# A change to a kernel

A Trainium2 kernel in Tile. Each change is traced through the code before it is run; then its result is given, and at the end why.

## The inputs

From the reference program:

~~~python
kernel_name = 'mk_perceiver_d1_seqx_r2_e246e9'
~~~

The reference program's inputs, by name, type and shape:

~~~text
x: float32 [8, 64, 512]
ctx_1024: float32 [8, 1601, 512]
L0_xattn_Wq: float32 [512, 512]
L0_xattn_bq: float32 [512]
L0_xattn_Wk: float32 [512, 512]
L0_xattn_bk: float32 [512]
L0_xattn_Wv: float32 [512, 512]
L0_xattn_bv: float32 [512]
L0_xattn_Wo: float32 [512, 512]
L0_xattn_bo: float32 [512]
L0_attn_Wk: float32 [512, 64]
L0_attn_Wv: float32 [512, 64]
L0_attn_Wq: float32 [8, 512, 64]
L0_attn_Wp: float32 [512, 512]
L0_attn_bp: float32 [512]
L0_ffn_rW: float32 [512, 8]
L0_ffn_rb: float32 [8]
L0_ffn_W1: float32 [8, 512, 2048]
L0_ffn_b1: float32 [8, 2048]
L0_ffn_W2: float32 [8, 2048, 512]
L0_ffn_b2: float32 [8, 512]
L0_ffn_sW1: float32 [2, 512, 2048]
L0_ffn_sb1: float32 [2, 2048]
L0_ffn_sW2: float32 [2, 2048, 512]
L0_ffn_sb2: float32 [2, 512]
~~~

## The kernel

This version passes the check below. Parts that the changes do not touch are left out, as marked.

~~~python
from contextlib import ExitStack, nullcontext
import numpy as np
import concourse.bass as bass
import concourse.tile as tile
from concourse import mybir
from concourse.masks import make_identity
from concourse._compat import with_exitstack
F32 = mybir.dt.float32
U32 = mybir.dt.uint32
I32 = mybir.dt.int32
AF = mybir.ActivationFunctionType
ALU = mybir.AluOpType
AX = mybir.AxisListType
PSUM = bass.MemoryType.PSUM
P = 128
B, SQ, E = 8, 64, 512
SKV = 1601
NT = B * SQ
NTT = NT // P
NC = E // P
H1, HD1 = 16, 32
NG = H1 // 4
# ... lines 23 to 27 left out
NHC = HID // P
NQ = 4
QW = HID // NQ
QC = NHC // NQ
EPS = 1e-5
NEG = -1e30
SEC = 512
NSEC = SKV // SEC
TAIL = SKV - NSEC * SEC
HF = SEC // 2
# ... lines 38 to 42 left out
class Plan:
    def __init__(self):
        self.units, self.others, self.now = [], [], 0.0
    def add(self, length, fn):
        self.units.append((self.now, fn))
        self.now += length
    def at(self, time, fn):
        self.others.append((time, len(self.others), fn))
    def emit(self):
        todo = sorted(self.others, key=lambda o: o[:2])
        for time, fn in self.units:
            while todo and todo[0][0] <= time:
                todo.pop(0)[2]()
# ... lines 56 to 58 left out
class InOrder:
    def __init__(self, tc, engine):
        self.tc, self.engine, self.last = tc, engine, None
    def bind(self):
        self.last = False
    def __getattr__(self, name):
        def ask(*args, **kw):
            with self.tc.issue_after(self.last.ins) if self.last else nullcontext():
                ins = getattr(self.engine, name)(*args, **kw)
            if self.last is not None:
                self.last = ins
            return ins
        return ask
@with_exitstack
def perceiver_kernel(
    ctx: ExitStack,
    tc: tile.TileContext,
    x, ctxT, wqT, wkT, wvT, woT, bq, bk, bv, bo,
# ... lines 77 to 79 left out
):
    nc = tc.nc
    act = InOrder(tc, nc.scalar)
    def pool(name, bufs, **kw):
        return ctx.enter_context(tc.tile_pool(name=name, bufs=bufs, **kw))
    const = pool("const", 1)
    big = pool("big", 1)
    w8p = pool("w8", 14)
    atp = pool("at", 5)
    npp = pool("np", 7)
    snp = pool("sn", 2)
    tlp = pool("tl", 2)
# ... lines 92 to 100 left out
    dram = pool("slots", 1, space=bass.MemoryType.DRAM)
    def w8(name):
        return w8p.tile([P, NC, 512], F32, tag="w8", name=name)
    def at4(name):
        return atp.tile([P, 1024], F32, tag="at", name=name)
    def np2(name):
        return npp.tile([P, 512], F32, tag="np", name=name)
    def sd(name):
        return sdp.tile([P, 512], F32, tag="sd", name=name)
    def psa(name):
        return ps_a.tile([P, 512], F32, tag="a", name=name)
    psx = psa
    def tiles(n):
        return [(t, min(P, n - t * P)) for t in range((n + P - 1) // P)]
    secs = [(b, k) for b in range(B) for k in range(NSEC)]
    def load_w(src, name, eng=None, chunks=1):
        t = w8(name)
        k = NC // chunks
        for c in range(0, NC, k):
            (eng or nc.sync).dma_start(
                out=t[:, c : c + k, :],
                in_=src[c * P : (c + k) * P, :].rearrange("(c p) f -> p c f", p=P),
            )
        return t
    cxs = {}
    def load_cx(i, chunks=1):
        b, k = secs[i]
        cxs[i] = w8("cx")
        n = NC // chunks
        for c in range(0, NC, n):
            nc.sync.dma_start(
                out=cxs[i][:, c : c + n, :],
                in_=ctxT[b, c * P : (c + n) * P, k * SEC : (k + 1) * SEC].rearrange(
# ... lines 134 to 139 stand in the diff
        for f in range(0, 512, n):
            nc.sync.dma_start(
                out=cxs[0][:, c, f : f + n], in_=ctxT[0, c * P : (c + 1) * P, f : f + n]
            )
            nc.scalar.dma_start(
                out=wk[:, c, f : f + n], in_=wkT[c * P : (c + 1) * P, f : f + n]
            )
    def bias_cols(src, n, name):
        t = const.tile([P, n], F32, name=name)
        nc.gpsimd.dma_start(out=t, in_=src)
        return t
    def bias_row(src, n, name):
        t = const.tile([P, n], F32, name=name)
# ... lines 153 to 158 stand in the diff
        nc.sync.dma_start(out=res[:, tt, :], in_=x[tt * P : (tt + 1) * P, :])
    wq = load_w(wqT, "wq", nc.scalar)
    bq_t = bias_cols(bq, NC, "bq_t")
    bo_t = sd("bo_t")
    def load_small(src, name):
        t = const.tile([P, NC, src.shape[1]], F32, name=name)
        nc.gpsimd.dma_start(out=t, in_=src.rearrange("(c p) f -> p c f", p=P))
        return t
    ident = const.tile([P, P], F32, name="ident")
    make_identity(nc, ident)
    eps_t = const.tile([P, 1], F32, name="eps_t")
    nc.vector.memset(eps_t, EPS)
    one_t = const.tile([P, 1], F32, name="one_t")
    nc.vector.memset(one_t, 1.0)
    ones = const.tile([P, P], F32, name="ones")
    nc.vector.memset(ones, 1.0)
    ps = psa("ps_one")
    for _ in range(9):
        nc.tensor.matmul(ps[:, :P], ones, ones, start=True, stop=True)
    qT = big.tile([P, NG, NT], F32, name="qT")
    mask = const.tile([P, 1, SQ], F32, name="mask")
    nc.gpsimd.memset(mask, 0.0)
    for j in range(2):
        m = mask[j * SQ : (j + 1) * SQ, 0, :]
        nc.gpsimd.affine_select(
            out=m, in_=m, compare_op=ALU.is_ge, fill=NEG, base=0,
# ... lines 185 to 201 left out
    xs = dram.tile([ROWS, E], F32, name="xs")
    ys_d = dram.tile([TOT + 1, E], F32, name="ys_d")
    yo_d = dram.tile([P + 1, E], F32, name="yo_d")
    xn_d = dram.tile([NTT, P, E], F32, name="xn_d")
    def clear():
        zero = np2("zero")
        nc.gpsimd.memset(zero, 0.0)
        clear.done = nc.gpsimd.dma_start(
            out=xs.rearrange("(n p) e -> p n e", p=P),
            in_=zero.rearrange("p (o e) -> p o e", o=1).to_broadcast([P, ROWS // P, E]),
# ... lines 212 to 214 left out
    class Norm:
# ... lines 216 to 222 left out
        def factors(self):
            self.rs = lnp.tile([P, 1], F32, name="ln_rs")
            act.activation(self.rs, self.mv[:, 1:2], AF.Sqrt, bias=eps_t)
            nc.vector.reciprocal(self.rs, self.rs)
            self.nb = lnp.tile([P, 1], F32, name="ln_nb")
            nc.vector.scalar_tensor_tensor(
                self.nb, self.mv[:, 0:1], -1.0, self.rs, ALU.mult, ALU.mult
            )
        def apply(self, xn):
            act.activation(
                xn, res[:, self.tt, :], AF.Identity, bias=self.nb, scale=self.rs
            )
    def transposed(dst, xn):
        pt = psx("pt").rearrange("p (c t) -> p c t", c=NC)
        for c in range(NC):
            nc.tensor.transpose(pt[:, c, :], xn[:, c * P : (c + 1) * P], ident)
        act.copy(dst, pt)
    def cols(t):
        return t.rearrange("p (c t) -> p c t", c=NC)
    plan = Plan()
    FULL = 3.43
    PROD = FULL / 2
    kTs, vs, attn = {}, {}, {}
    wkp, wvp = {}, {}
    def weight_parts(w, name):
        parts = {"a11": w[:, 0:2, 0:256], "a12": w[:, 2:4, 0:256],
                 "a21": w[:, 0:2, 256:512], "a22": w[:, 2:4, 256:512]}
        t = w8(name).rearrange("p k (c f) -> p k c f", c=2)
        for k in range(4):
            parts[f"s{k + 1}"] = t[:, k]
        for d, a, b, op in (("s1", "a21", "a22", ALU.add), ("s2", "s1", "a11", ALU.subtract),
# ... lines 254 to 264 stand in the diff
            t = w8("tx").rearrange("p k (c s) -> p k c s", c=2)
            tparts[i] = right_parts(cx) | {f"t{n + 1}": t[:, n] for n in range(4)}
        d, a, b = RIGHT[k]
        p = tparts[i]
        context_part.last = nc.gpsimd.tensor_tensor(p[d], p[a], p[b], ALU.subtract)
    ORDER = (("A", "a11", "b11"), ("C", "a12", "b21"), ("A", "s2", "t2"), ("B", "s1", "t1"),
             ("A", "s3", "t3"), ("B", "s4", "b22"), ("A", "a22", "t4"))
    def multiply(ps, w, x, keys, first=True, last=True):
        for k in range(ps.shape[1]):
            for c in range(2):
                l, r = (w, x) if keys else (x, w)
                nc.tensor.matmul(
                    ps[:, k, :], l[:, c, k * P : (k + 1) * P], r[:, c, :],
# ... lines 278 to 284 stand in the diff
            if not keys or half is None:
                if scale is None:
                    act.copy(dst, src)
                else:
                    act.activation(dst, src, AF.Copy, scale=scale)
                return
            for k in range(2):
                g = 2 * half + k
                act.activation(
                    dst[:, k], src[:, k], AF.Identity, bias=bias[:, g : g + 1],
                    scale=1.0 if scale is None else scale,
                )
        def join(dst, ps):
            if scale is None:
                nc.vector.tensor_tensor(dst, ps, dst, ALU.add)
            else:
                products.join = nc.vector.scalar_tensor_tensor(
                    dst, ps, scale, dst, ALU.mult, ALU.add
                )
# ... lines 304 to 321 stand in the diff
                join(st[0, 0], ps)
            elif n == 2:
                copy(st[0, 1], ps, 0)
# ... lines 325 to 331 stand in the diff
                join(st[0, 1], ps)
            else:
                copy(st[1, 0], ps, 1)
        return [lambda n=n: unit(n) for n in range(len(ORDER))]
    def first_keys():
        kTs[0] = w8("kT")
        ps = [psa("ps_k0") for _ in range(NG)]
        for c in range(NC):
            n = 256 if c == 0 else 512
            for f in range(0, 512, n):
                for g in range(NG):
                    nc.tensor.matmul(
                        ps[g][:, f : f + n], wk[:, c, g * P : (g + 1) * P],
                        cxs[0][:, c, f : f + n],
                        start=c == 0 and f == 0, stop=c == NC - 1, skip_group_check=True,
                    )
        for g in range(NG):
            act.activation(kTs[0][:, g, :], ps[g], AF.Identity, bias=bk_t[:, g : g + 1])
    def plain_values(cx, dst, w):
        ps = psa("ps_v0")
        for c in range(NC):
# ... lines 353 to 408 stand in the diff
            return tails[b, "k"], tails.get((b, "v")), TAIL
        i, k = b * NSEC + t // (SEC // P), t % (SEC // P)
        v = vs[i][:, k, :] if i in vs else None
        return kTs[i][:, :, k * P : (k + 1) * P], v, P
    def first_rows(tt):
        if tt == 0:
            first_rows.x = w8("xnT0")
        xn = sd("xn0")
        norm = Norm(tt)
        norm.stats()
        norm.factors()
        norm.apply(xn)
        transposed(first_rows.x[:, :, tt * P : (tt + 1) * P], xn)
        cxs["q"] = first_rows.x
    def add_bo(tt):
        with tc.issue_after(context_part.last.ins):
            nc.gpsimd.tensor_add(res[:, tt, :], res[:, tt, :], bo_t)
    wqp = {}
    Q_SCALE = float(1.0 / np.sqrt(HD1))
    def weigh_bq():
        nc.vector.tensor_scalar_mul(bqs_t, bq_t, Q_SCALE)
    bqs_t = const.tile([P, NC], F32, name="bqs_t")
    totals = {}
    parts = {}
    UNITS = [range(t, min(t + 2, per)) for t in range(0, per, 2)]
    def width(u):
        return len(UNITS[u]) * NG * SQ
    def score(b, u):
        n = len(UNITS[u])
        ps = parts[b, u] = [
            psa("ps_s")[:, : width(u)].rearrange("p (k g q) -> p k g q", k=n, g=NG)
            for _ in range(4)
        ]
        for k, t in enumerate(UNITS[u]):
            kT, _, w = tile_of(b, t)
            halves = [slice(0, w)] if w % 64 else [slice(o, o + 64) for o in range(0, w, 64)]
            for g in range(NG):
                for j in range(4):
                    rows = slice(32 * j, 32 * j + 32)
                    for h in halves:
                        nc.tensor.matmul(
                            ps[j][h, k, g, :], kT[rows, g, h], qT[rows, g, b * SQ : (b + 1) * SQ],
                            start=True, stop=True, skip_group_check=True,
                        )
    def convert(b, u, j):
        w, n, k = tile_of(b, UNITS[u][0])[2], width(u), len(UNITS[u])
        r = j // 2
        if j % 2 == 0:
            attn[b, u, r] = at4("at")
        at = attn[b, u, r]
        pos = at[:w, (j % 2) * n : (j % 2 + 1) * n]
        ps = parts[b, u][j][:w].rearrange("p k g q -> p (k g q)")
        neg = np2("neg")[:w, :n]
        act.activation(neg, ps, AF.Relu, scale=-1.0)
        act.activation(pos, ps, AF.Relu)
        act.activation(neg, neg, AF.Identity, bias=one_t[:w])
# ... lines 465 to 468 left out
        if u == 0 and r == 0:
            totals[b] = totp.tile([P, 2, 2, NG * SQ], F32, name="tot")
        tot = totals[b][:w, r]
        at = at[:w, : 2 * n].rearrange("p (j k c) -> p j k c", j=2, k=k)
        if u == 0:
            nc.gpsimd.tensor_add(tot, at[:, :, 0], at[:, :, 1])
        else:
            for i in range(k):
                nc.gpsimd.tensor_add(tot, tot, at[:, :, i])
    accs = {}
    def weigh(b, u):
        n = len(UNITS[u])
        if u == 0:
            accs[b] = ps_o.tile([P, NG, SQ], F32, tag="o", name="ps_o")
        at = [
            attn.pop((b, u, r))[:, : 2 * width(u)].rearrange(
                "p (j k g q) -> p j k g q", j=2, k=n, g=NG
# ... lines 486 to 488 left out
        for k, t in enumerate(UNITS[u]):
            _, v, w = tile_of(b, t)
            for g in range(NG):
                for j in range(4):
                    nc.tensor.matmul(
                        accs[b][32 * j : 32 * j + 32, g, :],
                        v[:w, (4 * g + j) * 32 : (4 * g + j + 1) * 32],
                        at[j // 2][:w, j % 2, k, g, :],
                        start=t == 0 and g == 0, stop=t == per - 1, skip_group_check=True,
                    )
        if u == len(UNITS) - 1:
            acc = accs.pop(b)
            accs[b] = accp.tile([P, NG, SQ], F32, name="o_sb")
            act.copy(accs[b], acc)
    ctT = {}
    recs = {}
    def sums(b):
        ps = psx("ps_sum")[:, : 4 * SQ]
        a = totals.pop(b)
        for j in range(4):
            nc.tensor.matmul(
                ps[32 * j : 32 * j + 32], ones[:, 0:32], a[:, j // 2, j % 2, :],
                start=True, stop=True, skip_group_check=True,
            )
        recs[b] = accp.tile([P, NG, SQ], F32, name="rec")
        act.copy(recs[b], ps.rearrange("p (g q) -> p g q", g=NG))
        sums.last = nc.vector.reciprocal(recs[b], recs[b])
    def finish(b):
        rec = recs.pop(b)
        if b % 2 == 0:
            ctT[b // 2] = sd("ctT")
        dst = cols(ctT[b // 2])[:, :, (b % 2) * SQ : (b % 2 + 1) * SQ]
        nc.gpsimd.tensor_mul(rec, accs.pop(b), rec)
        nc.gpsimd.tensor_tensor(
            dst, rec, bv_t.rearrange("p (g o) -> p g o", o=1).to_broadcast([P, NG, SQ]), ALU.add,
# ... lines 524 to 528 left out
    def chain(tt):
        st = {}
        halves = [slice(bb * SQ, (bb + 1) * SQ) for bb in range(2)]
        def project():
            ps = psx("ps_wo")
            c, wo = cols(ctT.pop(tt)), st.pop("wo")
            for g in range(NG):
                nc.tensor.matmul(ps, c[:, g, :], wo[:, g, :], start=g == 0, stop=g == NG - 1)
# ... lines 537 to 541 left out
        def apply():
# ... lines 543 to 553 left out
            st["wq"] = load_w(aWq, "awq")
        def turn():
            st["x"] = cols(sd("xnT_a"))
            transposed(st["x"], st.pop("xn"))
        def keys():
            ps = psx("ps_akv")[:, :P]
            wkv = st.pop("wkv")
            for k in range(2):
                cols_k = slice(k * HD2, (k + 1) * HD2)
                for c in range(NC):
                    for half in halves:
                        l, r = wkv[:, c, cols_k], st["x"][:, c, half]
                        if k:
                            l, r = r, l
                        nc.tensor.matmul(
                            ps[half, cols_k], l, r, start=c == 0, stop=c == NC - 1,
                            skip_group_check=True,
                        )
            st["kv"] = qhp.tile([P, P], F32, name="akv")
            act.copy(st["kv"], ps)
        def queries():
            ps = psx("ps_aq").rearrange("p (h q) -> p h q", h=H2)
            wq = st.pop("wq")
            for h in range(H2):
                for c in range(NC):
                    for half in halves:
                        nc.tensor.matmul(
                            ps[half, h, :], wq[:, c, h * HD2 : (h + 1) * HD2],
                            st["x"][:, c, half], start=c == 0, stop=c == NC - 1,
                            skip_group_check=True,
                        )
            st["qh"] = qhp.tile([P, H2, SQ], F32, name="aqh")
            act.mul(st["qh"], ps, float(E ** -0.5))
            st["wp"] = load_w(aWp, "awp")
        def scores():
            shape = [P, 2 * NP2, SQ]
            ps = [
                psx("ps_as")[:, : NP2 * SQ].rearrange("p (n s) -> p n s", s=SQ) for _ in halves
            ]
            for p in range(NP2):
                for bb, half in enumerate(halves):
                    nc.tensor.matmul(
# ... lines 596 to 598 left out
                        start=True, stop=True, skip_group_check=True,
# ... lines 600 to 608 left out
            nc.vector.tensor_tensor(s, s, mx.to_broadcast(shape), ALU.subtract)
# ... lines 610 to 617 left out
        def flip():
            pt = cols(psx("pt_s"))
            for p in range(NP2):
                for bb, half in enumerate(halves):
                    nc.tensor.matmul(
                        pt[half, p, :], st["s"][:, bb * NP2 + p, :], ident,
                        start=True, stop=True, skip_group_check=True,
                    )
            st["aT"] = sd("aT")
            act.copy(st["aT"], pt.rearrange("p a r -> p (a r)"))
        def values():
            po = psx("po_a")
            aT = st.pop("aT")
            for half in halves:
                nc.tensor.matmul(
                    po[half], st["kv"][half, HD2:], aT[half],
                    start=True, stop=True, skip_group_check=True,
                )
            po = po.rearrange("p (a j q) -> p a j q", a=NP2, j=2)
            st["oT"] = cols(sd("oT"))
            for half in halves:
                for j in range(2):
                    act.copy(
                        st["oT"][j * HD2 : (j + 1) * HD2, :, half], po[half, :, j, :]
                    )
        def output():
            ps = psx("ps_ap")
            o, wp = st.pop("oT"), st.pop("wp")
# ... lines 646 to 655 left out
        def rows():
            if tt == 0:
                shared_x["x"] = w8("xnT")
            transposed(shared_x["x"][:, :, tt * P : (tt + 1) * P], xns[tt])
            if tt < NTT - 1:
                xns.pop(tt)
# ... lines 662 to 672 left out
        return [start], [
            (project, 2), (factors, 2), (apply, 2), (turn, 0.5), (keys, 1), (queries, 1),
            (scores, 1), (exps, 2), (flip, 2), (values, 1),
            (output, 1), (factors, 2), (apply2, 2), (rows, 0.5), (gate, 1),
        ]
    def load_quarter(which, a, bb, e, q):
        if which == 0:
            w1t = w8("w1t")
# ... lines 681 to 687 left out
        w2t = w8("w2t")
        load_quarter.last = nc.sync.dma_start(
# ... lines 690 to 693 left out
    def room(n, name):
        if n == NC * 512:
            return w8(name).rearrange("p k f -> p (k f)")
        return at4(name) if n == 1024 else np2(name)[:, :n]
    class Halves:
# ... lines 699 to 701 left out
        def start(self):
            self.x = right_parts(self.source(), self.n)
            t = room(4 * self.n, "xt").rearrange("p (k c s) -> p k c s", k=4, c=2)
            self.x |= {f"t{n + 1}": t[:, n] for n in range(4)}
            for d, a, b in RIGHT:
                nc.vector.tensor_tensor(self.x[d], self.x[a], self.x[b], ALU.subtract)
        def load(self, k, q):
            self.w[k, q] = weight_parts(self.weights(k, q), f"sw{k}")
        def hidden(self, q):
            st = {}
            hf = self.n // 2
            def gelu(f, r, src=None):
                for k in range(2):
                    nc.scalar.activation(
                        st[f, r][:, k], (st[f, r] if src is None else src)[:, k], AF.Gelu,
                        bias=self.bias(q * QC + 2 * f + k),
                    )
            def join(f, r, ps):
                self.joined = nc.vector.tensor_tensor(st[f, r], ps, st[f, r], ALU.add)
                gelu(f, r)
            def unit(n):
                bank, a, b = ORDER[n]
                if n == 0:
                    h = self.h[q] = room(4 * self.n, "hq").rearrange("p (k s) -> p k s", k=4)
                    for f in range(2):
                        for r in range(2):
                            st[f, r] = h[:, 2 * f : 2 * f + 2, r * hf : (r + 1) * hf]
                fresh = bank not in st
                if fresh:
                    st[bank] = psa("ps_hh")[:, : 2 * hf].rearrange("p (k n) -> p k n", k=2)
                ps = st[bank]
                multiply(ps, self.w[0, q][a], self.x[b], True, first=fresh)
                if n in (0, 2, 3):
                    nc.scalar.copy(st[{0: (0, 0), 2: (0, 1), 3: (1, 1)}[n]], ps)
                elif n == 6:
                    gelu(1, 0, ps)
                else:
                    join(*{1: (0, 0), 4: (1, 1), 5: (0, 1)}[n], ps)
            return [lambda n=n: unit(n) for n in range(len(ORDER))]
        def combine(self, qs):
# ... lines 742 to 744 left out
            for k, q in enumerate(qs):
                p = self.right[q] = right_parts(self.h[q], self.n)
                t = pair()
                p |= {"t1": t[:, 0], "t2": t[:, 1], "t3": p["b12"], "t4": t4[:, k]}
            with tc.issue_after(self.joined.ins):
                for part in (RIGHT[:2], RIGHT[2:]):
                    for q in qs:
                        p = self.right[q]
                        for d, a, b in part:
                            nc.vector.tensor_tensor(p[d], p[a], p[b], ALU.subtract)
        def rows(self, i):
# ... lines 756 to 758 left out
            def unit(n):
                bank, a, b = ORDER[n]
                fresh = bank not in st
                if fresh:
                    st[bank] = psa("ps_hr")[:, : tt * 256].rearrange("p (k n) -> p k n", k=tt)
                ps = st[bank]
                if n == 0:
                    self.combine(qs)
                for q in qs:
                    multiply(
                        ps, self.w[1, q][a], self.right[q][b], False,
                        first=fresh and q == qs[0], last=q == qs[-1],
# ... lines 771 to 774 left out
        def units(self):
            todo = []
            for i, qs in enumerate(self.passes):
                first = [self.hidden(q) for q in qs]
                if self.n == SEC:
# ... lines 780 to 782 left out
                def begin(i=i, qs=qs, fn=first[0]):
                    with tc.issue_after(self.joined.ins) if i else nullcontext():
# ... lines 785 to 789 left out
                todo += [begin] + first[1:] + self.rows(i)
            return todo
    class SharedHalves(Halves):
        def __init__(self, e, qs, t0=0, n=SEC, store=False):
# ... lines 794 to 799 left out
        def bias(self, hc):
            return b1_t[:, self.e, hc : hc + 1]
        def put(self, i, n, f, r, ps):
            tt = self.n // 2 // P
            fs = slice(f * 256, (f + 1) * 256)
            y = res[:, self.t0 + r * tt : self.t0 + (r + 1) * tt, fs]
            for k in ((0, 1) if self.store and n == len(ORDER) - 1 else (slice(0, tt),)):
# ... lines 807 to 811 left out
            if n < NTT:
                with tc.issue_after(added.ins):
                    for j in range(2):
                        join_answer(back.pop((n, j)), n, j)
            for f, r, at_n in ((0, 0, 3), (1, 1, 4), (0, 1, 5), (1, 0, 6)):
                if n == at_n:
                    for k, queue in enumerate((nc.sync, nc.scalar)):
                        tt = 2 * r + k
                        fs = slice(f * 256, (f + 1) * 256)
# ... lines 821 to 824 left out
    def banks(n):
        return [psa("y") for k in range(n)]
    def first_load(k, q):
        w0[k, q] = load_quarter(k, sW1, sW2, 0, q)
    def first_hidden(hc):
        q, r = hc // QC, hc % QC
        if r == 0:
            h0[q] = w8("hTq")
        ps = psa("ps_h0")
        for c in range(NC):
            nc.tensor.matmul(
                ps[:, :N0], w0[0, q][:, c, r * P : (r + 1) * P], shared_x["x"][:, c, :N0],
                start=c == 0, stop=c == NC - 1,
            )
        act.activation(h0[q][:, r, :N0], ps[:, :N0], AF.Gelu, bias=b1_t[:, 0, hc : hc + 1])
    def first_second(hc):
        q, r = hc // QC, hc % QC
        if hc == 0:
            y0.extend(banks(NTT - 1))
        for tt in range(NTT - 1):
            y = y0[tt]
            nc.tensor.matmul(
                y, h0[q][:, r, tt * P : (tt + 1) * P], w0[1, q][:, r, :],
                start=hc == 0, stop=hc == N1 - 1,
            )
            if hc == N1 - 1:
                nc.vector.scalar_tensor_tensor(
                    res[:, tt, :], y, 1.0 / NSH, res[:, tt, :], ALU.mult, ALU.add
                )
    SPT = SEC // P
    tiles_in = [(b, t) for b in range(B) for t in range(per)]
    there = {}
    for i, (b, k) in enumerate(secs):
# ... lines 858 to 877 stand in the diff
                plan.add(PROD, u)
            for u in products("q", True, wqp, qT, Q_SCALE, bqs_t):
                plan.add(PROD, u)
            asked = plan.now
            for n in range(4):
                plan.at(asked - 9.0 + 1.5 * n, lambda n=n: context_part(0, n))
            for u in values0[2:]:
                plan.add(PROD, u)
            for tt in range(NTT):
                plan.at(plan.now + 4.0 * tt, lambda tt=tt: add_bo(tt))
            plan.add(0.0, act.bind)
        else:
            for u in products(i, True):
                plan.add(PROD, u)
            there[i] = plan.now
            for u in products(i, False):
                plan.add(PROD, u)
        last = len(plan.units)
        if i + 1 < len(secs):
            start = plan.now - 14 * PROD
            if i == 0:
                plan.at(0.1, lambda: load_cx(1))
                for n in range(4):
                    plan.at(plan.now - 8.0 + 2.0 * n, lambda n=n: context_part(1, n))
            else:
                plan.at(start + 0.1, lambda i=i: load_cx(i + 1))
# ... lines 904 to 913 stand in the diff
    nu = len(UNITS)
    place = [b * per + UNITS[u][0] for b, u in units]
    lag = max(
        there[b * NSEC + UNITS[u][-1] // SPT] - n * step
        for (b, u), n in zip(units, place) if u < nu - 1
    ) + 1.5
    lag = max(lag, 8 * FULL - 2 * step)
    when = [max(lag + n * step, asked + 1.0 + 0.8 * n * step) for n in place]
    wide = [len(UNITS[u]) for _, u in units]
    weighed = [t + (n + 1.5) * step for t, n in zip(when, wide)]
    weighed[-1] = when[-1] + 11.0
    def begin(u):
        score(*units[u])
        convert(*units[u], 0)
    for u, time in enumerate(when):
        plan.at(weighed[u], lambda u=u: weigh(*units[u]))
        plan.at(time, lambda u=u: begin(u))
        for j in range(1, 4):
# ... lines 932 to 937 stand in the diff
            b = 2 * tt + bb
            last = (b + 1) * nu - 1
            done = weighed[last]
            plan.at(min(when[last] + 2.4 * step, done), lambda b=b: sums(b))
            plan.at(done + 1.0, lambda b=b: finish(b))
        pre, steps = chain(tt)
        for fn in pre:
            plan.at(done - 10.0, fn)
        time = done + 1.0
        for fn, wide in steps:
            time += gap * (wide if tt < NTT - 1 else min(wide, 1))
            if fn in asks and tt < NTT - 1:
                time = min(t for t in when if t >= time - 8.0) + 6.0
            plan.at(time, fn)
    plan.at(end - 40.0, lambda: first_load(0, 0))
    plan.at(end - 20.0, lambda: first_load(0, 1))
    order = [("h", hc) for hc in range(QC)]
    for hc in range(QC, N1):
        order += [("h", hc), ("y", hc - QC)]
    order += [("y", hc) for hc in range(N1 - QC, N1)]
    loads = [(1, 0), (1, 1)]
    for k, (kind, hc) in enumerate(order):
        if k % 4 == 0 and k // 4 < len(loads):
            plan.add(0.0, lambda a=loads[k // 4]: first_load(*a))
        if kind == "h":
            plan.add(FULL * N0 / 512, lambda hc=hc: first_hidden(hc))
        else:
            plan.add(FULL * N0 / 512, lambda hc=hc: first_second(hc))
    REST = range(NQ // 2, NQ)
    for e in range(NSH):
        blk = SharedHalves(e, REST, 0, 2 * P)
        if e == 0:
            def fetch(blk=blk):
                with tc.issue_after(sums.last.ins):
# ... lines 972 to 974 left out
            plan.at(weighed[-1] + 1.5, fetch)
        plan.add(0.0, blk.start)
        for k, u in enumerate(blk.units()):
            plan.add(PROD / 2 if k < 2 * len(ORDER) else PROD, u)
# ... lines 979 to 1004 left out
    def probabilities(top):
        nc.vector.tensor_tensor(
            pr, top[:, :, 0:2], top[:, :, 0:1].to_broadcast([P, NTT, 2]), ALU.subtract
# ... lines 1008 to 1022 left out
    def route():
# ... lines 1024 to 1027 left out
        before = gp.tile([P, NTT + 1, NEXP], F32, name="before")
# ... lines 1029 to 1035 left out
        nc.vector.scalar_tensor_tensor(key, count, float(NEXP), iota, ALU.mult, ALU.subtract)
# ... lines 1037 to 1054 left out
        nc.vector.tensor_tensor(over, cnt_k, cap_t, ALU.subtract)
# ... lines 1056 to 1064 left out
        nc.vector.scalar_tensor_tensor(
            far_k, upto[:, 0:NEXP], float(P), cap_t, ALU.mult, ALU.subtract
# ... lines 1067 to 1100 left out
        for tt in range(NTT):
            for j in range(2):
# ... lines 1103 to 1107 left out
                for other in puts:
                    tc.declare_no_dep(put.ins, other.ins, reason="rows of different slots")
                whole(put, [clear.done], "the zeroes come first")
                puts.append(put)
    def weigh_biases():
# ... lines 1113 to 1116 left out
        for tt in range(NTT):
            nc.tensor.transpose(pw[:NE, tt, :], wt[:, tt, :], ident)
# ... lines 1119 to 1123 left out
    def whole(ins, others, reason):
        sync = mybir.DependencyInfo(mybir.DependencyClass.Sync, mybir.DependencyReason.DATA)
        for other in others:
            tc.add_manual_dep(ins.ins, other.ins.name, sync, reason=reason)
    def add_bias(tt):
        wT, b2_t = second_biases
        ps = psx("ps_b2")
# ... lines 1131 to 1135 left out
    class Shared:
# ... lines 1137 to 1147 left out
        def bias(self, hc):
            return b1_t[:, self.e, hc : hc + 1]
        def second(self, hc, hT):
            first, last = hc == self.hcs[0], hc == self.hcs[-1]
# ... lines 1152 to 1154 left out
            for k, tt in enumerate(self.tts):
                y = self.y[k]
                nc.tensor.matmul(
                    y, hT[:, k * P : (k + 1) * P], w2t[:, hc % QC, :], start=first, stop=last
                )
                if last:
# ... lines 1161 to 1165 left out
    class Routed:
        def __init__(self, e, r0, n, dst, o0):
            self.e, self.r0, self.n, self.dst, self.o0 = e, r0, n, dst, o0
# ... lines 1169 to 1173 left out
        def known(self):
            if self.b1e is None:
                if callable(self.e):
# ... lines 1177 to 1187 left out
        def start(self):
            self.x = at4("xgT").rearrange("p (c n) -> p c n", c=NC)
            for s, w in self.parts:
                xg = sd("xg")
                got = nc.gpsimd.dma_start(out=xg[:w], in_=self.source(s, w))
                if isinstance(self.r0, int):
                    whole(got, puts, "rows of all slots")
                pt = cols(psx("pt_x"))
                for c in range(NC):
                    nc.tensor.transpose(pt[:, c, :w], xg[:w, c * P : (c + 1) * P], ident[:w, :w])
                nc.vector.tensor_copy(self.x[:, :, s : s + w], pt[:, :, :w])
            self.x = self.x[:, :, : self.n]
        def bias(self, hc):
            return self.b1e[:, 0, hc : hc + 1]
        def answer(self, s, w, src):
            yo = sd("yo")
            nc.vector.tensor_copy(yo[:w], src)
            nc.gpsimd.dma_start(out=self.dst[self.o0 + s : self.o0 + s + w, :], in_=yo[:w])
        def second(self, hc, hT):
            first, last = hc == 0, hc == NHC - 1
# ... lines 1208 to 1210 left out
            if self.whole:
                for k, (s, w) in enumerate(self.parts):
                    nc.tensor.matmul(
                        self.y[k], hT[:, s : s + w], w2t, start=first, stop=last
                    )
                    if last:
# ... lines 1217 to 1219 left out
            for d in range(NC):
                nc.tensor.matmul(
                    y[d // 2][:, d % 2, :], w2t[:, d * P : (d + 1) * P], hT[:, : self.n],
                    start=first and d % 2 == 0, stop=last, skip_group_check=True,
                )
            if last:
                self.yT = at4("yT")[:, : NC * self.n].rearrange("p (c n) -> p c n", c=NC)
# ... lines 1227 to 1229 left out
        def turn(self):
            for s, w in self.parts:
                pt = ps_o.tile([P, NC, P], F32, tag="o", name="pt_y")
                for d in range(NC):
                    nc.tensor.transpose(pt[:w, d, :], self.yT[:, d, s : s + w], ident)
                self.answer(s, w, pt[:w].rearrange("p c d -> p (c d)"))
    class RoutedHalves(Halves):
# ... lines 1237 to 1242 left out
        def weights(self, k, q):
            with tc.issue_after(load_quarter.last.ins):
                self.of.known()
            return load_quarter(k, W1, W2, self.of.e, q)
        def bias(self, hc):
            return self.of.bias(hc)
        def put(self, i, n, f, r, ps):
            if i == 0 and n == 0:
                self.y = [sd("yo") for _ in range(2)]
# ... lines 1252 to 1256 left out
            if i == len(self.passes) - 1 and n >= 5:
                o = self.of.o0 + r * P
                nc.gpsimd.dma_start(out=self.of.dst[o : o + P, :], in_=self.y[r])
    later = []
    def run(blocks, at=None):
        pending = None
        for n, blk in enumerate(blocks):
            if isinstance(blk, Halves):
                if n == 0:
                    blk.start()
                units = blk.units()
                for k, fn in enumerate(units):
# ... lines 1269 to 1272 left out
                    if at and (n, k) in at:
                        at[n, k]()
                    if k == 3:
                        while later:
                            later.pop(0)()
                    if k == len(units) - 3 and n + 1 < len(blocks):
                        blocks[n + 1].start()
                continue
            for k, hc in enumerate(blk.hcs):
# ... lines 1282 to 1285 left out
                ph = psa("ps_h")
# ... lines 1287 to 1291 left out
                hT = np2("hT")
                nc.scalar.activation(hT[:, : blk.n], ph[:, : blk.n], AF.Gelu, bias=blk.bias(hc))
# ... lines 1294 to 1296 left out
                if at and (n, k) in at:
                    at[n, k]()
                if k == 3:
                    while later:
                        later.pop(0)()
# ... lines 1302 to 1305 left out
        while later:
            later.pop(0)()
# ... lines 1308 to 1312 left out
    def gather(src, idx, tt, j):
        g = sd("g") if j else np2("g")
# ... lines 1315 to 1324 left out
    def gather_all():
# ... lines 1326 to 1328 left out
        with tc.issue_after(asked.ins):
# ... lines 1330 to 1341 left out
    run(
# ... lines 1343 to 1351 left out
        at={
            (0, 0): routing,
            (3, 6): lambda: probabilities(tops.pop()),
# ... lines 1355 to 1373 left out
        nc.vector.tensor_single_scalar(ix, left, float(P), op=ALU.is_lt)
# ... lines 1375 to 1383 left out
def kernel(**inputs):
# ... lines 1385 to 1390 left out
    arrays = {
        "x": a["x"].reshape(NT, E),
        "ctxT": a["ctx_1024"].transpose(0, 2, 1),
# ... lines 1394 to 1403 left out
        "aWq": a["L0_attn_Wq"].transpose(1, 0, 2).reshape(E, H2 * HD2),
# ... lines 1405 to 1427 left out
    args.append(nc.dram_tensor("out_dram", (NT, E), F32, kind="ExternalOutput").ap())
# ... lines 1429 to 1431 left out
    return r.results[0]["out_dram"].reshape(B, SQ, E)
~~~

## The check

Each version is built for the chip and then run in the instruction-level simulator with its race detector on. The run must end, and the outputs must be finite and agree with the reference within bounds. A version can fail by a data race, a semaphore race, a deadlock, NaN or inf, wrong values, a read of memory that it has not written, or a refusal by the build. The simulator fills memory that was never written with NaN and refuses most reads of bytes that still belong to an earlier tile. Tile gives a tile its slot at its first write; tiles of one tag take their slots in the order in which the code first writes them, while other ready work may be reordered; a deadlock over slots is found when the kernel is built.

## Change 1, to the kernel above

~~~diff
--- before.py
+++ after.py
@@ -134,6 +134,22 @@
                     "(c p) s -> p c s", p=P
                 ),
             )
+    def right_parts(x, n=SEC):
+        return {"b11": x[:, 0:2, 0 : n // 2], "b12": x[:, 0:2, n // 2 : n],
+                "b21": x[:, 2:4, 0 : n // 2], "b22": x[:, 2:4, n // 2 : n]}
+    ROUND = TAIL - 1
+    NQB = B // 2
+    def load_tails(h):
+        t = w8("cxt")
+        cxs["t", h] = t[:, :, 0:256]
+        for k in range(NQB):
+            nc.sync.dma_start(
+                out=t[:, :, k * ROUND : (k + 1) * ROUND],
+                in_=ctxT[h * NQB + k, :, NSEC * SEC : SKV - 1].rearrange("(c p) s -> p c s", p=P),
+            )
+        tparts["t", h] = right_parts(t, 256) | {
+            f"t{n + 1}": t[:, n, 256:512].rearrange("p (c s) -> p c s", c=2) for n in range(4)
+        }
     cxs[0], wk = w8("cx"), w8("wk")
     for c in range(NC):
         n = 256 if c == 0 else 512
@@ -153,6 +169,8 @@
         nc.gpsimd.dma_start(out=t, in_=src.partition_broadcast(P))
         return t
     bk_t = bias_cols(bk, NC, "bk_t")
+    tparts = {}
+    load_tails(0)
     wv = load_w(wvT, "wv", nc.scalar)
     res = big.tile([P, NTT, E], F32, name="res")
     for tt in range(NTT):
@@ -254,11 +272,7 @@
                             ("s3", "a11", "a21", ALU.subtract), ("s4", "a12", "s2", ALU.subtract)):
             nc.vector.tensor_tensor(parts[d], parts[a], parts[b], op)
         return parts
-    def right_parts(x, n=SEC):
-        return {"b11": x[:, 0:2, 0 : n // 2], "b12": x[:, 0:2, n // 2 : n],
-                "b21": x[:, 2:4, 0 : n // 2], "b22": x[:, 2:4, n // 2 : n]}
     RIGHT = (("t1", "b12", "b11"), ("t2", "b22", "t1"), ("t3", "b22", "b12"), ("t4", "b21", "t2"))
-    tparts = {}
     def context_part(i, k):
         if k == 0:
             cx = cxs[i]
@@ -278,7 +292,7 @@
                     start=first and k == 0 and c == 0, stop=last and c == 1,
                     skip_group_check=True,
                 )
-    def products(i, keys, w=None, dst=None, scale=None, bias=bk_t):
+    def products(i, keys, w=None, dst=None, scale=None, bias=bk_t, hf=HF, fit=lambda ps: ps):
         st = {}
         w = (wkp if keys else wvp) if w is None else w
         def copy(dst, src, half):
@@ -304,18 +318,26 @@
         def unit(n):
             bank, a, b = ORDER[n]
             if n == 0:
-                t = dst
+                t = dst() if callable(dst) else dst
                 if t is None:
                     t = (kTs if keys else vs)[i] = w8("kT" if keys else "v")
+                kt = hf // P
                 for f in range(2):
                     for r in range(2):
-                        st[f, r] = t[:, 2 * f : 2 * f + 2, r * HF : (r + 1) * HF] if keys else \
-                            t[:, 2 * r : 2 * r + 2, f * 256 : (f + 1) * 256]
+                        if not keys:
+                            st[f, r] = t[:, kt * r : kt * r + kt, f * 256 : (f + 1) * 256]
+                        elif hf == HF:
+                            st[f, r] = t[:, 2 * f : 2 * f + 2, r * HF : (r + 1) * HF]
+                        else:
+                            st[f, r] = t[:, 2 * f : 2 * f + 2, 2 * r : 2 * r + 2, 0:ROUND]
             fresh = bank not in st
             if fresh:
-                st[bank] = psa("ps_k" if keys else "ps_v").rearrange("p (k n) -> p k n", k=2)
+                st[bank] = psa("ps_k" if keys else "ps_v")[:, : 2 * hf].rearrange(
+                    "p (k n) -> p k n", n=hf if keys else 256
+                )
             ps = st[bank]
             multiply(ps, w[a], tparts[i][b], keys, first=fresh)
+            ps = fit(ps)
             if n == 0:
                 copy(st[0, 0], ps, 0)
             elif n == 1:
@@ -325,7 +347,10 @@
             elif n == 3:
                 copy(st[1, 1], ps, None)
             elif n == 4:
-                u3 = snp.tile([P, 2, 256], F32, tag="sn", name="u3")
+                u3 = snp.tile([P, 512], F32, tag="sn", name="u3")[:, : 2 * hf].rearrange(
+                    "p (k n) -> p k n", n=hf if keys else 256
+                )
+                u3 = fit(u3)
                 copy(u3, ps, 1)
                 nc.gpsimd.tensor_add(st[1, 1], st[1, 1], u3)
             elif n == 5:
@@ -353,56 +378,78 @@
             nc.tensor.matmul(ps[:w], cx[:, c, :], wv[:, c, :], start=c == 0, stop=c == NC - 1)
         act.copy(dst, ps[:w])
     tails = {}
-    ROUND = TAIL - 1
-    odd_x = const.tile([P, NC, B], F32, name="odd_x")
+    odd_x = const.tile([P, NC, 32], F32, name="odd_x")
+    nc.vector.memset(odd_x, 0.0)
     for c in range(NC):
         nc.gpsimd.dma_start(
-            out=odd_x[:, c, :],
+            out=odd_x[:, c, 0:B],
             in_=ctxT[:, c * P : (c + 1) * P, SKV - 1 : SKV].rearrange("b p s -> p (b s)"),
         )
-    odd_v = const.tile([B, E], F32, name="odd_v")
+    odd_k = const.tile([P, NG, B], F32, name="odd_k")
+    vt_d = dram.tile([B, TAIL, E], F32, name="vt_d")
     nc.gpsimd.dma_start(out=bo_t, in_=bo.partition_broadcast(P))
     bv_t = bias_cols(bv, NC, "bv_t")
     rb_t = bias_row(rb, NEXP, "rb_t")
     rw_t = load_small(rW, "rw_t")
     b1_t = const.tile([P, NSH, NHC], F32, name="b1_t")
     nc.gpsimd.dma_start(out=b1_t, in_=sb1)
-    def load_tail(b):
-        cx = tails[b, "x"] = tlp.tile([P, NC, 2 * TAIL], F32, name="cxt", bufs=1)
-        for k in range(2):
-            nc.sync.dma_start(
-                out=cx[:, :, k * ROUND : (k + 1) * ROUND],
-                in_=ctxT[b + k, :, NSEC * SEC : SKV - 1].rearrange("(c p) s -> p c s", p=P),
-            )
-        nc.gpsimd.tensor_copy(cx[:, :, 2 * ROUND :], odd_x[:, :, b : b + 2])
-    def tail_keys(b):
-        kT = tlp.tile([P, NG, 2, TAIL], F32, name="kTt")
-        cx = tails[b, "x"]
+    def odd_rows():
+        ps = psa("ps_odd")
+        for c in range(NC):
+            for j in range(4):
+                w = (wk, wv)[j // 2]
+                nc.tensor.matmul(
+                    ps[32 * j : 32 * j + 32, 0:256], odd_x[:, c, :],
+                    w[:, c, (j % 2) * 256 : (j % 2 + 1) * 256],
+                    start=c == 0, stop=c == NC - 1, skip_group_check=True,
+                )
+        rows = [np2("odd") for _ in range(2)]
+        for j in range(4):
+            act.copy(
+                rows[j // 2][0:B, (j % 2) * 256 : (j % 2 + 1) * 256], ps[32 * j : 32 * j + B, 0:256]
+            )
+        nc.scalar.dma_start(
+            out=vt_d[:, ROUND:TAIL, :].rearrange("b o e -> b (o e)"), in_=rows[1][0:B, :]
+        )
+        pt = psa("pt_odd")[:, : NG * B].rearrange("p (g b) -> p g b", g=NG)
         for g in range(NG):
-            ps = psa("ps_kt")[:, : 2 * TAIL]
-            for c in range(NC):
-                nc.tensor.matmul(
-                    ps, wk[:, c, g * P : (g + 1) * P], cx[:, c, :], start=c == 0, stop=c == NC - 1
-                )
-            for s in (slice(0, ROUND), slice(ROUND, TAIL)):
-                act.activation(
-                    kT[:, g, :, s],
-                    ps[:, 2 * s.start : 2 * s.stop].rearrange("p (k s) -> p k s", k=2),
-                    AF.Identity, bias=bk_t[:, g : g + 1],
-                )
-        for k in range(2):
-            tails[b + k, "k"] = kT[:, :, k, :]
-    def tail_values(b):
-        x = tails[b, "x"]
-        ps = psa("ps_vt")
-        for c in range(NC):
-            nc.tensor.matmul(
-                ps, x[:, c, 0 : 2 * ROUND], wv[:, c, :], start=c == 0, stop=c == NC - 1
-            )
-        for k in range(2):
-            v = tails[b + k, "v"] = tlp.tile([P, E], F32, name="vt")
-            act.copy(v[:ROUND], ps[k * ROUND : (k + 1) * ROUND])
-            nc.gpsimd.dma_start(out=v[ROUND:TAIL, :], in_=odd_v[b + k : b + k + 1, :])
+            nc.tensor.transpose(pt[:, g, :], rows[0][0:B, g * P : (g + 1) * P], ident[0:B, 0:B])
+        for g in range(NG):
+            act.activation(odd_k[:, g, :], pt[:, g, :], AF.Identity, bias=bk_t[:, g : g + 1])
+    def tail_parts(h):
+        p = tparts["t", h]
+        for d, a, b in RIGHT:
+            nc.gpsimd.tensor_tensor(p[d], p[a], p[b], ALU.subtract)
+    def tail_products(h):
+        def keys():
+            kT = tlp.tile([P, NG, NQB, TAIL], F32, name="kTt", bufs=1)
+            nc.gpsimd.tensor_copy(
+                kT[:, :, :, ROUND:TAIL].rearrange("p g b o -> p g (b o)"),
+                odd_k[:, :, h * NQB : (h + 1) * NQB],
+            )
+            for k in range(NQB):
+                tails[h * NQB + k, "k"] = kT[:, :, k, :]
+            return kT
+        def values():
+            v = tails["v", h] = at4("vh").rearrange("p (k e) -> p k e", k=2)
+            return v
+        ku = products(
+            ("t", h), True, dst=keys, hf=P,
+            fit=lambda ps: ps.rearrange("p k (b s) -> p k b s", s=ROUND),
+        )
+        vu = products(("t", h), False, dst=values, hf=P)
+        def last():
+            vu[-1]()
+            v = tails.pop(("v", h))
+            for k in range(NQB):
+                nc.sync.dma_start(
+                    out=vt_d[h * NQB + k, 0:ROUND, :],
+                    in_=v[(k % 2) * ROUND : (k % 2 + 1) * ROUND, k // 2, :],
+                )
+        return ku[:2] + vu[:2] + ku[2:] + vu[2:-1] + [last]
+    def load_vt(b):
+        tails[b, "v"] = tlp.tile([P, E], F32, name="vt")
+        nc.sync.dma_start(out=tails[b, "v"][0:TAIL, :], in_=vt_d[b])
     per = NSEC * SEC // P + 1
     def tile_of(b, t):
         if t == per - 1:
@@ -858,20 +905,20 @@
         if i == 0:
             plan.add(4 * FULL, first_keys)
             there[i] = plan.now
-            plan.at(0.05, lambda: (load_tail(0), weigh_bq(), wqp.update(weight_parts(wq, "sq"))))
-            plan.add(FULL, lambda: plain_values(odd_x, odd_v, B))
-            plan.add(FULL, lambda: tail_keys(0))
-            plan.add(FULL, lambda: tail_values(0))
+            def early():
+                tail_parts(0)
+                wkp.update(weight_parts(wk, "sk"))
+                wvp.update(weight_parts(wv, "sv"))
+                weigh_bq()
+                wqp.update(weight_parts(wq, "sq"))
+            plan.at(0.05, early)
+            plan.add(2.0, odd_rows)
+            for u in tail_products(0):
+                plan.add(PROD / 2, u)
             for tt in range(NTT):
                 plan.add(0.5, lambda tt=tt: first_rows(tt))
             for n in range(4):
                 plan.at(plan.now + 0.01 * n, lambda n=n: context_part("q", n))
-            def sums_of_weights(to, w, name):
-                with tc.issue_after(products.join.ins):
-                    to.update(weight_parts(w, name))
-            plan.at(plan.now + 3.5 * PROD, lambda: sums_of_weights(wvp, wv, "sv"))
-            plan.at(plan.now + 7.5 * PROD, lambda: sums_of_weights(wkp, wk, "sk"))
-            wvp.update({"a11": wv[:, 0:2, 0:256], "a12": wv[:, 2:4, 0:256]})
             tparts[0] = right_parts(cxs[0])
             values0 = products(0, False)
             for u in values0[:2]:
@@ -904,10 +951,11 @@
                 for n in range(4):
                     plan.at(plan.now - (6.5 - 1.5 * n) * PROD, lambda i=i, n=n: context_part(i + 1, n))
         if k == NSEC - 1:
-            if b % 2 == 0 and b:
-                plan.at(plan.now - 20.0, lambda b=b: load_tail(b))
-                plan.add(FULL, lambda b=b: tail_keys(b))
-                plan.add(FULL, lambda b=b: tail_values(b))
+            if b == NQB:
+                plan.at(plan.now - 30.0, lambda: load_tails(1))
+                plan.at(plan.now - 15.0, lambda: tail_parts(1))
+                for u in tail_products(1):
+                    plan.add(PROD / 2, u)
     end = plan.now
     step = (end - 14.0) / len(tiles_in)
     units = [(b, u) for b in range(B) for u in range(len(UNITS))]
@@ -932,6 +980,8 @@
             plan.at(time + 0.25 * j * wide[u] * step, lambda u=u, j=j: convert(*units[u], j))
         if u == 3 * nu:
             plan.at(time, clear)
+        if units[u][1] == nu - 1:
+            plan.at(time - 20.0, lambda b=units[u][0]: load_vt(b))
     for tt in range(NTT):
         gap = 5.0 if tt < NTT - 1 else 3.2
         for bb in range(2):
~~~

### Trace

1. The diff, hunk by hunk.
   - `right_parts` moves up. `load_tails(h)` takes a `w8` tile and fills columns 0:256 from four batches.
   - `tparts` and `load_tails(0)` come before `wv`.
   - `products` gains `hf` and `fit`, a callable `dst`, and new shapes for the bank and `u3`.
   - `odd_x` grows to 32 columns. `odd_k` and the DRAM tile `vt_d` appear. `odd_rows`, `tail_parts`, `tail_products` and `load_vt` replace the old tail code.
   - The first section's plan is new: `early`, `odd_rows`, 14 tail units.
   - The second half of the tails is placed after batch 4.
   - `load_vt(b)` is planned 20.0 before each batch's last score unit.

2. `load_tails` constants: `TAIL` = 1601 - 1536 = 65, `ROUND` = 64, `NQB` = 4. Trips k = 0, 1, 3 write columns 0:64, 64:128 and 192:256. `right_parts(t, 256)` cuts these at 128. The t-parts are `t[:, n, 256:512]` seen as [P, 2, 128], which the loads do not touch. `tail_parts` writes t1 to t4 before `tail_products` reads them: `early` at 0.05 for half 0, `tail_parts(1)` at now - 15 for half 1. The operands are defined.

3. Shapes in `products` with hf = 128.
   - For keys, the bank is 256 columns seen as [P, 2, 128], and `fit` makes it [P, 2, 2, 64]. The target `t[:, 2f:2f+2, 2r:2r+2, 0:ROUND]` has the same shape.
   - For values, the bank is [P, 1, 256] and the target is `t[:, r:r+1, f*256:...]`.
   - `multiply` loops over `ps.shape[1]`, so 2 and 1 trips, with 128-wide stationary parts. `fit` is applied after it.
   - `u3` gets the same forms. These agree.

4. `odd_rows`: can the four matmul groups clear each other's bits? Output j sits on partitions 32j to 32j+31, and each has `start=c == 0`. The Trainium skill's PSUM page gives the zero region as bank by written quadrant, so the four are separate. `odd_x` is zeroed before its columns 0:B are loaded, so columns 8 to 31 are defined. The transposes read `rows[0][0:B]` whole, both 256 halves written by j = 0 and 1. Row 64 of every batch goes to `vt_d` from `rows[1]`. This is sound.

5. `kTt` has `bufs=1`, so half 1 needs half 0's last reader, the tail score of batch 3. Does that score come first in the code? Plan times are needed.
   - `PROD` = 1.715. `first_keys` ends at 13.72, `odd_rows` at 15.72, the 14 tail units of 0.8575 at 27.725, and the four `first_rows` at 29.725.
   - Two value units, seven q units and five value units add 24.01, giving 53.735.
   - Each later section adds 14 × 1.715 = 24.01.
   - The second tail block adds 12.005. `end` = 53.735 + 23 × 24.01 + 12.005 = 617.97.
   - `step` = (617.97 - 14) / 104 = 5.8074.

6. `lag`: the largest `there - n * step` must be found.
   - Section 1, n = 4: 65.74 - 23.23 = 42.51.
   - Section 2, n = 8: 89.75 - 46.46 = 43.29.
   - Section 5, n = 21: 161.78 - 121.96 = 39.82.
   - Section 17, after the second tail, n = 73: 461.905 - 423.94 = 37.97.
   - Each batch takes 72.03 of plan against 75.50 of steps, so batch 0 has the peak.
   - `lag` = 43.29 + 1.5 = 44.79, above 8 × 3.43 - 11.6 = 15.8. The other bound, `asked + 1.0 + 0.8 * n * step`, stays lower for larger n.
   - Batch 3's tail score, n = 51, is at 44.79 + 296.18 = 340.97. The second tail block starts at 53.735 + 14 × 24.01 = 389.875. The reader comes first, so the single `kTt` buffer causes no cycle.

7. The same clock applies to `vt_d`. The writer of rows 0:64 for batches 4 to 7 is the `nc.sync.dma_start` in `last`, the fourteenth unit: `ku[:2] + vu[:2] + ku[2:] + vu[2:-1] + [last]`. It is at 389.875 + 13 × 0.8575 = 401.02. The reader is `load_vt(4)`, planned by `plan.at(time - 20.0, ...)`. Batch 4's unit 6 has n = 52 + 12 = 64, so `time` = 44.79 + 371.67 = 416.46, and the load is at 396.46.

8. Does `emit` really place the read first? It runs every `at` entry whose time is not above the next unit's time, then the unit. Tail unit 8 is at 389.875 + 6.86 = 396.735, the first not below 396.46. So `load_vt(4)` is issued before unit 8, and `last` follows five units later. No left-out line lies between these; the plan's additions up to `end` are all printed.

9. What does the load read? `in_=vt_d[b]` covers rows 0 to 64 of batch 4. Row 64 was written by `odd_rows`. Rows 0 to 63 have no writer before it in the code. Tile takes dependencies in traced order, so the later write in `last` is held behind this read as a write after a read, rather than the read behind the write. The load takes unwritten DRAM on every schedule.

10. Other batches. Batch 0 loads at 44.79 + 69.69 - 20 = 94.5, after half 0's writes near 27. Batch 5 loads at about 471.96, well after 401. Only batch 4 is early, by about 4.6 plan units. The bytes go into `tails[4, "v"]`, which `weigh` feeds to the PE as `v[:w, ...]` with w = 65, so NaN would reach batch 4's attention output if the read were not caught.

11. `w8` slots: at the start the order is cx, wk, cxt, wv, wq, kT, sk, sv, sq, cx 1, xnT0, tx q, v, tx 0, which is 14. The next `tx` can take cxt's slot, whose last readers are the tail units. Later pressure from `load_tails(1)` is one tile for a short time; the sum with all chain weights is not formed here. SBUF use falls in `tlp` and `const`.

12. Weighing: the certain fault is batch 4's `load_vt` reading rows 0:64 of `vt_d[4]` before `last` writes them. A slot cycle in `w8` is only possible and nothing points to it. The forecast is a read of never-written memory, with NaN as its consequence.

Verdict before the run: it reads memory that it has not written, or goes out of bounds (chance of passing: 5 in 100).

### Result

The version produced NaN or inf.

~~~text
NonfiniteError: vt_d_199 has 32768 nan elements, 98.46153846153847%
~~~

## Trying a fix

Step 9 found this, with its clock in steps 7 and 8: the 32768 NaN elements of `vt_d_199` are 64 × 512 of the 65 × 512 that `load_vt(4)` reads, 64/65 = 98.46 percent. The load must be traced after `last` and before batch 4's final `weigh`.

~~~diff
--- before.py
+++ after.py
@@ -982,5 +982,5 @@
             plan.at(time, clear)
         if units[u][1] == nu - 1:
-            plan.at(time - 20.0, lambda b=units[u][0]: load_vt(b))
+            plan.at(time - 10.0, lambda b=units[u][0]: load_vt(b))
     for tt in range(NTT):
         gap = 5.0 if tt < NTT - 1 else 3.2
~~~

`load_vt(4)` moves to 406.46, after `last` at 401.02, and stays before its `weigh` at about 430.98, so Tile holds the read behind the write. The margin of 5.4 plan units covers the rounding. No tile is added, and `vt` still needs only the slot of two batches earlier. The risk left is a wrong value or a race in the new tail products that the NaN hid. Chance of passing: 85 in 100.

The patched version passed the check.

The run confirms that `load_vt(4)` at 406.46, behind `last` at 401.02, clears the NaN, and no second fault shows; the patched version was not run on a chip. The patch cures the fault. For each batch it gives up 10 plan units of lead: batch 4's load now precedes its `weigh` by 24.5 instead of 34.5. Nothing but plan times keeps the store ahead of the reload, so a changed `step` or `lag` needs a new count.

## Why change 1 failed

The rule follows from the code and from Tile's traced-order dependencies: a read traced before its writer gets no wait on it. Before the change `tail_values` itself put the tile it wrote into `tails[b + k, "v"]`, so a use could not be traced ahead of its writer.

A chip would be harmed too: rows 0 to 63 of batch 4's tail values would be whatever DRAM held, and `weigh` multiplies them (not run).

The trace in hindsight. Steps 7 to 9 decided it. Recounted, `end` 617.97, `step` 5.8074, `lag` 44.79 and the load times 94.5 and 471.96 hold. The checker stopped on NaN at the `vt_d` read itself, the event of step 9, before the PE use in step 10.

Step 8 rests partly on the end of `emit`, which is left out: the call of the unit after the printed `while`. Step 11's `w8` sum was left unformed. The patched version keeps those tiles and moves only the load, and it passes, so no slot cycle stops it; the same holds for the single `kTt` buffer of step 5.

To carry over. When the writer and the reader of a tile are both placed by computed plan times, compute both times for every batch, above all the first one that each block of writers serves, and check that the writer is emitted first.
